# Starting credit of one on the direct-sum hand-off semaphores between the Scalar, Vector and Tensor engines

A Trainium2 kernel in raw Bass, reviewed for correctness before it was run.

## The reference

~~~python
import numpy as np
import jax
import jax.numpy as jnp
def _softmax(x, axis=-1):
    return jax.nn.softmax(x, axis=axis)
def _gelu(x):
    return jax.nn.gelu(x, approximate=True)
def _silu(x):
    return jax.nn.silu(x)
def _sigmoid(x):
    return jax.nn.sigmoid(x)
def _layernorm(x, axis=-1, eps=1e-05):
    m = jnp.mean(x, axis=axis, keepdims=True)
    v = jnp.var(x, axis=axis, keepdims=True)
    return (x - m) / jnp.sqrt(v + eps)
def _scatter_add(tgt, idx, src, axis=0):
    return tgt.at[idx].add(src)
def _segment_sum(src, seg, n):
    return jax.ops.segment_sum(src, seg, n)
kernel_name = 'mk_dlrm_tower_d1_rec_r8_7016a3'
def setup_inputs(seed: int=0):
    np.random.seed(seed)
    _w = jnp.asarray
    def _rec_inputs():
        import jax
        import jax.numpy as jnp
        _tk = jax.random.key(seed)
        dense_ctx = jax.random.normal(jax.random.fold_in(_tk, 190), (1024, 16), jnp.float32)
        ids = jnp.stack([jax.random.randint(jax.random.fold_in(_tk, 200 + f), (1024,), 0, v, jnp.int32) for f, v in enumerate([1250, 1000, 12500, 1250, 125000, 12500, 1250, 1250, 1250, 1250, 1000, 1250, 1000, 125000, 1000, 125000, 1250, 1250, 12500, 125000, 12500, 12500, 1250, 1000, 1250, 1000, 1250, 125000, 12500, 1000, 1000, 1000, 12500, 1250, 1250, 125000, 125000, 1250, 1000])], axis=1)
        tbl_0 = 0.05 * jax.random.normal(jax.random.fold_in(_tk, 500 + 0), (1250, 16), jnp.float32)
        tbl_1 = 0.05 * jax.random.normal(jax.random.fold_in(_tk, 500 + 1), (1000, 16), jnp.float32)
        tbl_2 = 0.05 * jax.random.normal(jax.random.fold_in(_tk, 500 + 2), (12500, 16), jnp.float32)
        tbl_3 = 0.05 * jax.random.normal(jax.random.fold_in(_tk, 500 + 3), (1250, 16), jnp.float32)
        tbl_4 = 0.05 * jax.random.normal(jax.random.fold_in(_tk, 500 + 4), (125000, 16), jnp.float32)
        tbl_5 = 0.05 * jax.random.normal(jax.random.fold_in(_tk, 500 + 5), (12500, 16), jnp.float32)
        tbl_6 = 0.05 * jax.random.normal(jax.random.fold_in(_tk, 500 + 6), (1250, 16), jnp.float32)
        tbl_7 = 0.05 * jax.random.normal(jax.random.fold_in(_tk, 500 + 7), (1250, 16), jnp.float32)
        tbl_8 = 0.05 * jax.random.normal(jax.random.fold_in(_tk, 500 + 8), (1250, 16), jnp.float32)
        tbl_9 = 0.05 * jax.random.normal(jax.random.fold_in(_tk, 500 + 9), (1250, 16), jnp.float32)
        tbl_10 = 0.05 * jax.random.normal(jax.random.fold_in(_tk, 500 + 10), (1000, 16), jnp.float32)
        tbl_11 = 0.05 * jax.random.normal(jax.random.fold_in(_tk, 500 + 11), (1250, 16), jnp.float32)
        tbl_12 = 0.05 * jax.random.normal(jax.random.fold_in(_tk, 500 + 12), (1000, 16), jnp.float32)
        tbl_13 = 0.05 * jax.random.normal(jax.random.fold_in(_tk, 500 + 13), (125000, 16), jnp.float32)
        tbl_14 = 0.05 * jax.random.normal(jax.random.fold_in(_tk, 500 + 14), (1000, 16), jnp.float32)
        tbl_15 = 0.05 * jax.random.normal(jax.random.fold_in(_tk, 500 + 15), (125000, 16), jnp.float32)
        tbl_16 = 0.05 * jax.random.normal(jax.random.fold_in(_tk, 500 + 16), (1250, 16), jnp.float32)
        tbl_17 = 0.05 * jax.random.normal(jax.random.fold_in(_tk, 500 + 17), (1250, 16), jnp.float32)
        tbl_18 = 0.05 * jax.random.normal(jax.random.fold_in(_tk, 500 + 18), (12500, 16), jnp.float32)
        tbl_19 = 0.05 * jax.random.normal(jax.random.fold_in(_tk, 500 + 19), (125000, 16), jnp.float32)
        tbl_20 = 0.05 * jax.random.normal(jax.random.fold_in(_tk, 500 + 20), (12500, 16), jnp.float32)
        tbl_21 = 0.05 * jax.random.normal(jax.random.fold_in(_tk, 500 + 21), (12500, 16), jnp.float32)
        tbl_22 = 0.05 * jax.random.normal(jax.random.fold_in(_tk, 500 + 22), (1250, 16), jnp.float32)
        tbl_23 = 0.05 * jax.random.normal(jax.random.fold_in(_tk, 500 + 23), (1000, 16), jnp.float32)
        tbl_24 = 0.05 * jax.random.normal(jax.random.fold_in(_tk, 500 + 24), (1250, 16), jnp.float32)
        tbl_25 = 0.05 * jax.random.normal(jax.random.fold_in(_tk, 500 + 25), (1000, 16), jnp.float32)
        tbl_26 = 0.05 * jax.random.normal(jax.random.fold_in(_tk, 500 + 26), (1250, 16), jnp.float32)
        tbl_27 = 0.05 * jax.random.normal(jax.random.fold_in(_tk, 500 + 27), (125000, 16), jnp.float32)
        tbl_28 = 0.05 * jax.random.normal(jax.random.fold_in(_tk, 500 + 28), (12500, 16), jnp.float32)
        tbl_29 = 0.05 * jax.random.normal(jax.random.fold_in(_tk, 500 + 29), (1000, 16), jnp.float32)
        tbl_30 = 0.05 * jax.random.normal(jax.random.fold_in(_tk, 500 + 30), (1000, 16), jnp.float32)
        tbl_31 = 0.05 * jax.random.normal(jax.random.fold_in(_tk, 500 + 31), (1000, 16), jnp.float32)
        tbl_32 = 0.05 * jax.random.normal(jax.random.fold_in(_tk, 500 + 32), (12500, 16), jnp.float32)
        tbl_33 = 0.05 * jax.random.normal(jax.random.fold_in(_tk, 500 + 33), (1250, 16), jnp.float32)
        tbl_34 = 0.05 * jax.random.normal(jax.random.fold_in(_tk, 500 + 34), (1250, 16), jnp.float32)
        tbl_35 = 0.05 * jax.random.normal(jax.random.fold_in(_tk, 500 + 35), (125000, 16), jnp.float32)
        tbl_36 = 0.05 * jax.random.normal(jax.random.fold_in(_tk, 500 + 36), (125000, 16), jnp.float32)
        tbl_37 = 0.05 * jax.random.normal(jax.random.fold_in(_tk, 500 + 37), (1250, 16), jnp.float32)
        tbl_38 = 0.05 * jax.random.normal(jax.random.fold_in(_tk, 500 + 38), (1000, 16), jnp.float32)
        _rk = jax.random.fold_in(_tk, 7)
        W_top1 = 0.0606339 * jax.random.normal(jax.random.fold_in(_tk, 801), (272, 512), jnp.float32)
        W_top2 = 0.0441942 * jax.random.normal(jax.random.fold_in(_tk, 802), (512, 256), jnp.float32)
        W_top3 = 0.0625 * jax.random.normal(jax.random.fold_in(_tk, 803), (256, 1), jnp.float32)
        b_top1 = jnp.zeros((512,), jnp.float32)
        b_top2 = jnp.zeros((256,), jnp.float32)
        return (dense_ctx, ids, tbl_0, tbl_1, tbl_2, tbl_3, tbl_4, tbl_5, tbl_6, tbl_7, tbl_8, tbl_9, tbl_10, tbl_11, tbl_12, tbl_13, tbl_14, tbl_15, tbl_16, tbl_17, tbl_18, tbl_19, tbl_20, tbl_21, tbl_22, tbl_23, tbl_24, tbl_25, tbl_26, tbl_27, tbl_28, tbl_29, tbl_30, tbl_31, tbl_32, tbl_33, tbl_34, tbl_35, tbl_36, tbl_37, tbl_38, W_top1, b_top1, W_top2, b_top2, W_top3)
    dense_ctx, ids, tbl_0, tbl_1, tbl_2, tbl_3, tbl_4, tbl_5, tbl_6, tbl_7, tbl_8, tbl_9, tbl_10, tbl_11, tbl_12, tbl_13, tbl_14, tbl_15, tbl_16, tbl_17, tbl_18, tbl_19, tbl_20, tbl_21, tbl_22, tbl_23, tbl_24, tbl_25, tbl_26, tbl_27, tbl_28, tbl_29, tbl_30, tbl_31, tbl_32, tbl_33, tbl_34, tbl_35, tbl_36, tbl_37, tbl_38, W_top1, b_top1, W_top2, b_top2, W_top3 = _rec_inputs()
    def _L0_rec_setup():
        import jax, jax.numpy as jnp
        import numpy as np
        B, F0, D = (256, 39, 16)
        LAYER_SIZES = [128, 128, 128]
        key = jax.random.key(seed)
        ks = jax.random.split(key, 1 + 2 * len(LAYER_SIZES))
        inputs = jax.random.normal(ks[0], (B, F0, D), dtype=jnp.float32)
        out = {'inputs': inputs}
        field_nums = [F0]
        for i, size in enumerate(LAYER_SIZES):
            fk = field_nums[-1]
            fan_in = F0 * fk
            scale = np.sqrt(2.0 / (fan_in + size)).astype(np.float32)
            out[f'w{i}'] = jax.random.normal(ks[1 + 2 * i], (F0, fk, size), dtype=jnp.float32) * scale
            out[f'b{i}'] = jnp.zeros((size,), dtype=jnp.float32)
            field_nums.append(size // 2)
        return out
    _L0_rec_all = _L0_rec_setup()
    _L0_rec_in = {k: v for k, v in _L0_rec_all.items() if k in ('w0', 'w1', 'w2', 'b0', 'b1', 'b2')}
    del _L0_rec_all
    return {'dense_ctx': dense_ctx, 'ids': ids, 'tbl_0': tbl_0, 'tbl_1': tbl_1, 'tbl_2': tbl_2, 'tbl_3': tbl_3, 'tbl_4': tbl_4, 'tbl_5': tbl_5, 'tbl_6': tbl_6, 'tbl_7': tbl_7, 'tbl_8': tbl_8, 'tbl_9': tbl_9, 'tbl_10': tbl_10, 'tbl_11': tbl_11, 'tbl_12': tbl_12, 'tbl_13': tbl_13, 'tbl_14': tbl_14, 'tbl_15': tbl_15, 'tbl_16': tbl_16, 'tbl_17': tbl_17, 'tbl_18': tbl_18, 'tbl_19': tbl_19, 'tbl_20': tbl_20, 'tbl_21': tbl_21, 'tbl_22': tbl_22, 'tbl_23': tbl_23, 'tbl_24': tbl_24, 'tbl_25': tbl_25, 'tbl_26': tbl_26, 'tbl_27': tbl_27, 'tbl_28': tbl_28, 'tbl_29': tbl_29, 'tbl_30': tbl_30, 'tbl_31': tbl_31, 'tbl_32': tbl_32, 'tbl_33': tbl_33, 'tbl_34': tbl_34, 'tbl_35': tbl_35, 'tbl_36': tbl_36, 'tbl_37': tbl_37, 'tbl_38': tbl_38, 'W_top1': W_top1, 'b_top1': b_top1, 'W_top2': W_top2, 'b_top2': b_top2, 'W_top3': W_top3, 'L0_rec_w0': _L0_rec_in['w0'], 'L0_rec_w1': _L0_rec_in['w1'], 'L0_rec_w2': _L0_rec_in['w2'], 'L0_rec_b0': _L0_rec_in['b0'], 'L0_rec_b1': _L0_rec_in['b1'], 'L0_rec_b2': _L0_rec_in['b2']}
def reference(dense_ctx, ids, tbl_0, tbl_1, tbl_2, tbl_3, tbl_4, tbl_5, tbl_6, tbl_7, tbl_8, tbl_9, tbl_10, tbl_11, tbl_12, tbl_13, tbl_14, tbl_15, tbl_16, tbl_17, tbl_18, tbl_19, tbl_20, tbl_21, tbl_22, tbl_23, tbl_24, tbl_25, tbl_26, tbl_27, tbl_28, tbl_29, tbl_30, tbl_31, tbl_32, tbl_33, tbl_34, tbl_35, tbl_36, tbl_37, tbl_38, W_top1, b_top1, W_top2, b_top2, W_top3, L0_rec_w0, L0_rec_w1, L0_rec_w2, L0_rec_b0, L0_rec_b1, L0_rec_b2):
    import jax
    import jax.numpy as jnp
    def _L0_rec_ref(inputs, w0, w1, w2, b0, b1, b2):
        import jax, jax.numpy as jnp
        import numpy as np
        B, F0, D = (256, 39, 16)
        LAYER_SIZES = [128, 128, 128]
        x0 = inputs
        xk = inputs
        params = [(w0, b0), (w1, b1), (w2, b2)]
        n_layers = len(params)
        direct = []
        for idx, (W, b) in enumerate(params):
            z = jnp.einsum('bhd,bkd,hks->bsd', x0, xk, W) + b[None, :, None]
            z = jax.nn.relu(z)
            if idx != n_layers - 1:
                half = z.shape[1] // 2
                xk = z[:, :half, :]
                direct.append(z[:, half:, :])
            else:
                direct.append(z)
        logit = jnp.sum(jnp.concatenate(direct, axis=1), axis=-1)
        return logit
    e = jnp.stack([tbl_0[ids[:, 0]], tbl_1[ids[:, 1]], tbl_2[ids[:, 2]], tbl_3[ids[:, 3]], tbl_4[ids[:, 4]], tbl_5[ids[:, 5]], tbl_6[ids[:, 6]], tbl_7[ids[:, 7]], tbl_8[ids[:, 8]], tbl_9[ids[:, 9]], tbl_10[ids[:, 10]], tbl_11[ids[:, 11]], tbl_12[ids[:, 12]], tbl_13[ids[:, 13]], tbl_14[ids[:, 14]], tbl_15[ids[:, 15]], tbl_16[ids[:, 16]], tbl_17[ids[:, 17]], tbl_18[ids[:, 18]], tbl_19[ids[:, 19]], tbl_20[ids[:, 20]], tbl_21[ids[:, 21]], tbl_22[ids[:, 22]], tbl_23[ids[:, 23]], tbl_24[ids[:, 24]], tbl_25[ids[:, 25]], tbl_26[ids[:, 26]], tbl_27[ids[:, 27]], tbl_28[ids[:, 28]], tbl_29[ids[:, 29]], tbl_30[ids[:, 30]], tbl_31[ids[:, 31]], tbl_32[ids[:, 32]], tbl_33[ids[:, 33]], tbl_34[ids[:, 34]], tbl_35[ids[:, 35]], tbl_36[ids[:, 36]], tbl_37[ids[:, 37]], tbl_38[ids[:, 38]]], axis=1)
    z = _L0_rec_ref(e, L0_rec_w0, L0_rec_w1, L0_rec_w2, L0_rec_b0, L0_rec_b1, L0_rec_b2)
    z = z.reshape(z.shape[0], -1)
    h = jnp.concatenate([z, dense_ctx], axis=1)
    h = jnp.maximum(h @ W_top1 + b_top1, 0.0)
    h = jnp.maximum(h @ W_top2 + b_top2, 0.0)
    y = h @ W_top3
    return y
_drawn_inputs = setup_inputs
def setup_inputs(seed=0):
    import zlib
    import numpy as np
    out = dict(_drawn_inputs(seed))
    spreads = {'b_top1': (0.0, 2.0),
     'b_top2': (0.0, 2.0),
     'L0_rec_b0': (0.0, 0.34),
     'L0_rec_b1': (0.0, 0.535),
     'L0_rec_b2': (0.0, 0.8)}
    factors = {'tbl_0': 8.0,
     'tbl_1': 8.0,
     'tbl_2': 8.0,
     'tbl_3': 8.0,
     'tbl_4': 8.0,
     'tbl_5': 8.0,
     'tbl_6': 8.0,
     'tbl_7': 8.0,
     'tbl_8': 8.0,
     'tbl_9': 8.0,
     'tbl_10': 8.0,
     'tbl_11': 8.0,
     'tbl_12': 8.0,
     'tbl_13': 8.0,
     'tbl_14': 8.0,
     'tbl_15': 8.0,
     'tbl_16': 8.0,
     'tbl_17': 8.0,
     'tbl_18': 8.0,
     'tbl_19': 8.0,
     'tbl_20': 8.0,
     'tbl_21': 8.0,
     'tbl_22': 8.0,
     'tbl_23': 8.0,
     'tbl_24': 8.0,
     'tbl_25': 8.0,
     'tbl_26': 8.0,
     'tbl_27': 8.0,
     'tbl_28': 8.0,
     'tbl_29': 8.0,
     'tbl_30': 8.0,
     'tbl_31': 8.0,
     'tbl_32': 8.0,
     'tbl_33': 8.0,
     'tbl_34': 8.0,
     'tbl_35': 8.0,
     'tbl_36': 8.0,
     'tbl_37': 8.0,
     'tbl_38': 8.0,
     'L0_rec_w0': 8.0,
     'L0_rec_w1': 6.24,
     'L0_rec_w2': 4.552,
     'dense_ctx': 8.0}
    for name, (base, spread) in spreads.items():
        noise = np.random.default_rng([zlib.crc32(name.encode()), seed]).standard_normal(out[name].shape)
        drawn = base * np.exp(spread * noise) if base else spread * noise
        out[name] = jnp.asarray(drawn.astype(out[name].dtype))
    for name, factor in factors.items():
        out[name] = (out[name] * factor).astype(out[name].dtype)
    return out
~~~

## The kernel before

This version passed the check below.

~~~python
from contextlib import ExitStack
import concourse.bass as bass
from concourse import mybir
F32 = mybir.dt.float32
I32 = mybir.dt.int32
ALU = mybir.AluOpType
ACT = mybir.ActivationFunctionType
AX_X = mybir.AxisListType.X
P = 128
FIELDS = 39
DIM = 16
BATCH = 1024
SIZE = 128
HALF = SIZE // 2
TILE = 1024
SAMPLES = TILE // DIM
TILES = BATCH // SAMPLES
BANK = 512
NB = TILE // BANK
GROUPS = P // FIELDS
GP = GROUPS * FIELDS
SLOTS = -(-SAMPLES // GROUPS)
LAST_SLOTS = SAMPLES - (GROUPS - 1) * SLOTS
ROTATIONS = FIELDS // 2 + 1
C0 = -(-ROTATIONS // GROUPS)
C0_ROWS = [FIELDS * min(GROUPS, ROTATIONS - GROUPS * c) for c in range(C0)]
C1 = -(-FIELDS // 2)
C1_ROWS = [HALF * min(2, FIELDS - 2 * c) for c in range(C1)]
PAIR = 2
PAIRS0 = -(-C0 // PAIR)
PAIRS1 = -(-C1 // PAIR)
PAIRS_TILE = PAIRS0 + 2 * PAIRS1
RING = 3
SPREAD = 4
SPREADS = -(-C1 // SPREAD)
PREP = PAIRS0 + PAIRS1
assert PAIRS_TILE % RING == 0
H1 = 512
H2 = 256
CTX = 16
M1 = H1 // P
M2 = H2 // P
NH = BATCH // BANK
def tower(nc, table, ids, offsets, ctx_t, w0a, w0b, w1, w2, b0, b1, b2, wt1, bt1, wt2, bt2, wt3, out):
    with ExitStack() as ctx:
        def sb(name, shape, dt=F32):
            return ctx.enter_context(nc.sbuf_tensor(name, shape, dt))
        def sem(name):
            return ctx.enter_context(nc.semaphore(name))
        x0_dram = nc.dram_tensor("x0_rows", [TILES, 2 * FIELDS, TILE], F32, kind="Internal").ap()
        ids_sb = sb("ids_sb", [GP, TILES * SLOTS], I32)
        offsets_sb = sb("offsets_sb", [GP, SLOTS], I32)
        rows_sb = sb("rows_sb", [GP, SLOTS], I32)
        gathered = sb("gathered", [GP, SLOTS * DIM])
        x0_rep = sb("x0_rep", [GP, TILE])
        x0_rot = sb("x0_rot", [GP, C0, TILE])
        x0_spread = sb("x0_spread", [P, C1, TILE])
        prod = sb("prod", [P, RING, PAIR, TILE])
        x1 = sb("x1", [P, TILE])
        x2 = sb("x2", [P, TILE])
        direct01 = sb("direct01", [P, TILE])
        direct2 = sb("direct2", [P, TILE])
        w0_sb = sb("w0_sb", [GP, C0, SIZE])
        w0b_sb = sb("w0b_sb", [GP, C0, SIZE])
        w1_sb = sb("w1_sb", [P, C1, SIZE])
        w2_sb = sb("w2_sb", [P, C1, SIZE])
        b0_sb = sb("b0_sb", [P, 1])
        b1_sb = sb("b1_sb", [P, 1])
        b2_sb = sb("b2_sb", [P, 1])
        z = sb("z", [P, 2, BATCH])
        ctx_sb = sb("ctx_sb", [CTX, BATCH])
        wt1_sb = sb("wt1_sb", [P, 2, H1])
        wt1c_sb = sb("wt1c_sb", [CTX, H1])
        wt2_sb = sb("wt2_sb", [P, M1, H2])
        wt3_sb = sb("wt3_sb", [P, M2])
        bt1_sb = sb("bt1_sb", [P, M1])
        bt2_sb = sb("bt2_sb", [P, M2])
        h1 = x0_spread[:, 0:M1, :]
        h2 = x0_spread[:, M1:M1 + M2, :]
        y = x0_spread[0:1, M1 + M2, :]
        ps = ctx.enter_context(nc.psum_tensor("ps", [P, 8, BANK], F32))
        ps0, ps1, ps2 = (ps[:, NB * i:NB * i + NB, :] for i in range(3))
        ids_loaded = sem("ids_loaded")
        rows_ready = sem("rows_ready")
        rows_seen = sem("rows_seen")
        tile_gathered = sem("tile_gathered")
        x0_written = sem("x0_written")
        rep_loaded = sem("rep_loaded")
        rot_loaded = sem("rot_loaded")
        spread_loaded = [sem(f"spread_loaded{i}") for i in range(SPREADS)]
        w0_zeroed = sem("w0_zeroed")
        w0_loaded = sem("w0_loaded")
        w0_ready = sem("w0_ready")
        w1_loaded = sem("w1_loaded")
        w2_loaded = sem("w2_loaded")
        biases_loaded = sem("biases_loaded")
        top_loaded = sem("top_loaded")
        prod_ready = sem("prod_ready")
        prod_used = sem("prod_used")
        x1_ready = sem("x1_ready")
        x2_ready = sem("x2_ready")
        direct0_ready = sem("direct0_ready")
        direct1_ready = sem("direct1_ready")
        direct2_ready = sem("direct2_ready")
        sum01_done = sem("sum01_done")
        sum2_done = sem("sum2_done")
        h1_done = sem("h1_done")
        h1_ready = sem("h1_ready")
        h2_done = sem("h2_done")
        h2_ready = sem("h2_ready")
        y_done = sem("y_done")
        y_ready = sem("y_ready")
        out_written = sem("out_written")
        def end0(tile):
            return PREP + (tile - 1) * PAIRS_TILE + PAIRS0
        def end1(tile):
            return PREP + tile * PAIRS_TILE
        def end2(tile):
            return end0(tile + 1) + PAIRS1
        block = ctx.enter_context(nc.Block())
        @block.gpsimd
        def _(pool):
            pool.wait_ge(ids_loaded, 32)
            def gather_tile(t):
                nc.gpsimd.tensor_tensor(rows_sb[:], ids_sb[:, bass.ds(t * SLOTS, SLOTS)], offsets_sb[:],
                                        ALU.add).then_inc(rows_ready, 1)
                pool.wait_ge(rows_ready, t + 1)
                pool.sem_inc(rows_seen, 1)
                for j in range(SLOTS):
                    nc.gpsimd.indirect_dma_start(
                        gathered[:, DIM * j:DIM * (j + 1)], None, table[:, :],
                        bass.IndirectOffsetOnAxis(ap=rows_sb[:, j:j + 1], axis=0),
                    ).then_inc(tile_gathered, 16)
                pool.wait_ge(tile_gathered, 16 * SLOTS * (t + 1))
                for r in range(GROUPS):
                    n = DIM * (SLOTS if r < GROUPS - 1 else LAST_SLOTS)
                    src = gathered[FIELDS * r:FIELDS * (r + 1), 0:n]
                    for twice in range(2):
                        dst = bass.AP(tensor=x0_dram.tensor,
                                      offset=t * (2 * FIELDS * TILE) + (twice * FIELDS * TILE + r * SLOTS * DIM),
                                      ap=[[TILE, FIELDS], [1, n]])
                        pool.dma_start(dst, src).then_inc(x0_written, 16)
                pool.wait_ge(x0_written, 16 * 2 * GROUPS * (t + 1))
            with pool.Fori(0, TILES) as t:
                gather_tile(t)
        @block.sync
        def _(sp):
            sp.dma_start(ids_sb[:], ids).then_inc(ids_loaded, 16)
            sp.dma_start(offsets_sb[:], offsets).then_inc(ids_loaded, 16)
            for g in range(GROUPS):
                n = -(-(ROTATIONS - g) // GROUPS)
                rows = slice(FIELDS * g, FIELDS * (g + 1))
                sp.dma_start(w0_sb[rows, 0:n, :], w0a[g::GROUPS].rearrange("c i s -> i c s")).then_inc(w0_loaded, 16)
            sp.wait_ge(w0_zeroed, 1)
            for g in range(GROUPS):
                n = -(-(ROTATIONS - g) // GROUPS)
                rows = slice(FIELDS * g, FIELDS * (g + 1))
                first = 1 if g == 0 else 0
                sp.dma_start(w0b_sb[rows, first:n, :],
                             w0b[g + GROUPS * first::GROUPS].rearrange("c i s -> i c s")).then_inc(w0_loaded, 16)
            def x0_rows(t, first, pattern):
                return bass.AP(tensor=x0_dram.tensor, offset=t * (2 * FIELDS * TILE) + first * TILE, ap=pattern)
            def load_rotations(t):
                sp.wait_ge(x0_written, 16 * 2 * GROUPS * (t + 1))
                for g in range(GROUPS):
                    rows = slice(FIELDS * g, FIELDS * (g + 1))
                    n = -(-(ROTATIONS - g) // GROUPS)
                    sp.dma_start(x0_rep[rows, :], x0_rows(t, 0, [[TILE, FIELDS], [1, TILE]])).then_inc(rep_loaded, 16)
                    sp.dma_start(x0_rot[rows, 0:n, :],
                                 x0_rows(t, g, [[TILE, FIELDS], [GROUPS * TILE, n], [1, TILE]])).then_inc(rot_loaded, 16)
            def load_spread(t, i):
                c = SPREAD * i
                for g in range(2):
                    n = min(SPREAD, (FIELDS - g + 1) // 2 - c)
                    sp.dma_start(x0_spread[HALF * g:HALF * (g + 1), c:c + n, :],
                                 x0_rows(t, 2 * c + g, [[0, HALF], [2 * TILE, n], [1, TILE]])
                                 ).then_inc(spread_loaded[i], 16)
            load_rotations(0)
            for i in range(SPREADS):
                load_spread(0, i)
                if i == 0:
                    sp.dma_start(w1_sb[:, 0:C1 - 1, :],
                                 w1[0:(C1 - 1) * P, :].rearrange("(c p) s -> p c s", p=P)).then_inc(w1_loaded, 16)
                    sp.dma_start(w1_sb[0:HALF, C1 - 1, :], w1[(C1 - 1) * P:, :]).then_inc(w1_loaded, 16)
                    for b, b_sb in ((b0, b0_sb), (b1, b1_sb), (b2, b2_sb)):
                        sp.dma_start(b_sb[:], b.rearrange("(s a) -> s a", a=1)).then_inc(biases_loaded, 16)
            sp.dma_start(w2_sb[:, 0:C1 - 1, :],
                         w2[0:(C1 - 1) * P, :].rearrange("(c p) s -> p c s", p=P)).then_inc(w2_loaded, 16)
            sp.dma_start(w2_sb[0:HALF, C1 - 1, :], w2[(C1 - 1) * P:, :]).then_inc(w2_loaded, 16)
            for dst, src in ((ctx_sb[:], ctx_t),
                             (wt1_sb[:], wt1[0:2 * P, :].rearrange("(c p) n -> p c n", p=P)),
                             (wt1c_sb[:], wt1[2 * P:, :]),
                             (wt2_sb[:], wt2.rearrange("(c p) n -> p c n", p=P)),
                             (wt3_sb[:], wt3), (bt1_sb[:], bt1), (bt2_sb[:], bt2)):
                sp.dma_start(dst, src).then_inc(top_loaded, 16)
            with sp.Fori(0, TILES - 1) as t:
                sp.wait_ge(prod_ready, end1(t) - PAIRS1)
                load_rotations(t + 1)
                for i in range(SPREADS):
                    sp.wait_ge(prod_ready, end0(t + 1) + min(SPREAD // PAIR * (i + 1), PAIRS1))
                    load_spread(t + 1, i)
            sp.wait_ge(y_ready, NH)
            sp.dma_start(out.rearrange("b a -> a b"), y).then_inc(out_written, 16)
            sp.wait_ge(out_written, 16)
        @block.vector
        def _(dve):
            nc.vector.memset(w0b_sb[:, 0, :], 0.0).then_inc(w0_zeroed, 1)
            dve.wait_ge(w0_loaded, 16 * 2 * GROUPS)
            nc.vector.tensor_tensor(w0_sb[:, 0:C0 - 1, :], w0_sb[:, 0:C0 - 1, :], w0b_sb[:, 0:C0 - 1, :],
                                    ALU.add).then_inc(w0_ready, 1)
            rows = C0_ROWS[C0 - 1]
            nc.vector.tensor_tensor(w0_sb[0:rows, C0 - 1, :], w0_sb[0:rows, C0 - 1, :], w0b_sb[0:rows, C0 - 1, :],
                                    ALU.add).then_inc(w0_ready, 1)
            def runs(chunk_rows, pair):
                cs = list(range(PAIR * pair, min(PAIR * pair + PAIR, len(chunk_rows))))
                if len({chunk_rows[c] for c in cs}) == 1:
                    return [(0, cs[0], len(cs), chunk_rows[cs[0]])]
                return [(k, c, 1, chunk_rows[c]) for k, c in enumerate(cs)]
            def products(slot, pair, chunk_rows, left, right):
                for k, c, n, rows in runs(chunk_rows, pair):
                    last = nc.vector.tensor_tensor(prod[0:rows, slot, k:k + n, :], left(rows, c, n),
                                                   right(rows, c, n), ALU.mult)
                last.then_inc(prod_ready, 1)
            def same(x):
                return lambda rows, c, n: x[0:rows, :].unsqueeze(1).to_broadcast([rows, n, TILE])
            def chunks_of(x):
                return lambda rows, c, n: x[0:rows, c:c + n, :]
            def layer0(t, at, count):
                dve.wait_ge(rep_loaded, 16 * GROUPS * (t + 1))
                dve.wait_ge(rot_loaded, 16 * GROUPS * (t + 1))
                for q in range(PAIRS0):
                    if at + q >= RING:
                        dve.wait_ge(prod_used, count + (q + 1 - RING))
                    products((at + q) % RING, q, C0_ROWS, same(x0_rep), chunks_of(x0_rot))
            def layer12(t, at, count, x, after):
                for q in range(PAIRS1):
                    if x is x1 and PAIR * q % SPREAD == 0:
                        dve.wait_ge(spread_loaded[PAIR * q // SPREAD], 32 * (t + 1))
                    if at + q >= RING:
                        dve.wait_ge(prod_used, count + (q + 1 - RING))
                    products((at + q) % RING, q, C1_ROWS, chunks_of(x0_spread), same(x))
                    if q == 1:
                        after()
            def sum_dims(z_out, src):
                return nc.vector.tensor_reduce(z_out, src.rearrange("p (b d) -> p b d", d=DIM), AX_X, ALU.add)
            def sum01(t):
                dve.wait_ge(direct0_ready, t + 1)
                dve.wait_ge(direct1_ready, t + 1)
                sum_dims(z[:, 0, bass.ds(t * SAMPLES, SAMPLES)], direct01[:, :]).then_inc(sum01_done, 1)
            def sum2(t):
                dve.wait_ge(direct2_ready, t + 1)
                sum_dims(z[:, 1, bass.ds(t * SAMPLES, SAMPLES)], direct2[:, :]).then_inc(sum2_done, 1)
            layer0(0, 0, 0)
            dve.wait_ge(x1_ready, 2)
            layer12(0, PAIRS0, PAIRS0, x1, lambda: None)
            with dve.Fori(0, TILES - 1) as t:
                at = PREP
                layer0(t + 1, at, t * PAIRS_TILE + at)
                dve.wait_ge(x2_ready, 2 * (t + 1))
                at += PAIRS0
                layer12(t, at, t * PAIRS_TILE + at, x2, lambda: sum01(t))
                dve.wait_ge(x1_ready, 2 * (t + 2))
                at += PAIRS1
                layer12(t + 1, at, t * PAIRS_TILE + at, x1, lambda: sum2(t))
            last = TILES - 1
            dve.wait_ge(x2_ready, 2 * TILES)
            layer12(last, PREP + last * PAIRS_TILE, PREP + last * PAIRS_TILE, x2, lambda: sum01(last))
            sum2(last)
            for n in range(NH):
                dve.wait_ge(y_done, n + 1)
                nc.vector.tensor_copy(y[:, BANK * n:BANK * (n + 1)], ps[0:1, n, :]).then_inc(y_ready, 1)
        @block.tensor
        def _(pe):
            def layer(at, count, chunk_rows, w, out_ps):
                for q in range(-(-len(chunk_rows) // PAIR)):
                    pe.wait_ge(prod_ready, count + (q + 1))
                    for k in range(PAIR):
                        c = PAIR * q + k
                        if c >= len(chunk_rows):
                            continue
                        rows = chunk_rows[c]
                        for n in range(NB):
                            mm = nc.tensor.matmul(out_ps[:, n, :], w[0:rows, c, :],
                                                  prod[0:rows, (at + q) % RING, k, BANK * n:BANK * (n + 1)],
                                                  start=(c == 0), stop=(c == len(chunk_rows) - 1))
                    mm.then_inc(prod_used, 1)
            pe.wait_ge(w0_ready, 2)
            layer(0, 0, C0_ROWS, w0_sb, ps0)
            pe.wait_ge(w1_loaded, 32)
            layer(PAIRS0, PAIRS0, C1_ROWS, w1_sb, ps1)
            pe.wait_ge(w2_loaded, 32)
            with pe.Fori(0, TILES - 1) as t:
                at = PREP
                pe.wait_ge(direct0_ready, t + 1)
                layer(at, t * PAIRS_TILE + at, C0_ROWS, w0_sb, ps0)
                at += PAIRS0
                pe.wait_ge(direct2_ready, t)
                layer(at, t * PAIRS_TILE + at, C1_ROWS, w2_sb, ps2)
                at += PAIRS1
                pe.wait_ge(direct1_ready, t + 1)
                layer(at, t * PAIRS_TILE + at, C1_ROWS, w1_sb, ps1)
            pe.wait_ge(direct2_ready, TILES - 1)
            at = PREP + (TILES - 1) * PAIRS_TILE
            layer(at, at, C1_ROWS, w2_sb, ps2)
            pe.wait_ge(top_loaded, 16 * 7)
            pe.wait_ge(direct2_ready, TILES)
            pe.wait_ge(sum01_done, TILES)
            pe.wait_ge(sum2_done, TILES)
            for n in range(NH):
                cols = slice(BANK * n, BANK * (n + 1))
                for m in range(M1):
                    outs = slice(P * m, P * (m + 1))
                    nc.tensor.matmul(ps[:, M1 * n + m, :], wt1_sb[:, 0, outs], z[:, 0, cols], start=True, stop=False)
                    nc.tensor.matmul(ps[:, M1 * n + m, :], wt1_sb[:, 1, outs], z[:, 1, cols], start=False, stop=False)
                    nc.tensor.matmul(ps[:, M1 * n + m, :], wt1c_sb[:, outs], ctx_sb[:, cols],
                                     start=False, stop=True).then_inc(h1_done, 1)
            for n in range(NH):
                for m in range(M2):
                    pe.wait_ge(h1_ready, M1 * (n + 1))
                    for c in range(M1):
                        mm = nc.tensor.matmul(ps[:, M1 * n + m, :], wt2_sb[:, c, P * m:P * (m + 1)],
                                              h1[:, c, BANK * n:BANK * (n + 1)], start=(c == 0), stop=(c == M1 - 1))
                    mm.then_inc(h2_done, 1)
            for n in range(NH):
                pe.wait_ge(h2_ready, M2 * (n + 1))
                for c in range(M2):
                    mm = nc.tensor.matmul(ps[0:1, n, :], wt3_sb[:, c:c + 1], h2[:, c, BANK * n:BANK * (n + 1)],
                                          start=(c == 0), stop=(c == M2 - 1))
                mm.then_inc(y_done, 1)
        @block.scalar
        def _(act):
            def relu(dst, src, bias):
                return nc.scalar.activation(dst, src, ACT.Relu, bias=bias)
            def flat(out_ps, rows):
                return out_ps[rows, :, :].rearrange("p n c -> p (n c)")
            LOW, HIGH = slice(0, HALF), slice(HALF, SIZE)
            def split_outputs(t, end, out_ps, bias, x, x_ready, direct, direct_ready):
                act.wait_ge(prod_used, end)
                for half in (LOW, HIGH):
                    relu(x[half, :], flat(out_ps, LOW), bias[LOW, :]).then_inc(x_ready, 1)
                act.wait_ge(sum01_done, t)
                relu(direct, flat(out_ps, HIGH), bias[HIGH, :]).then_inc(direct_ready, 1)
            def outputs0(t, end):
                split_outputs(t, end, ps0, b0_sb, x1, x1_ready, direct01[LOW, :], direct0_ready)
            def outputs1(t):
                split_outputs(t, end1(t), ps1, b1_sb, x2, x2_ready, direct01[HIGH, :], direct1_ready)
            def outputs2(t, end):
                act.wait_ge(prod_used, end)
                act.wait_ge(sum2_done, t)
                relu(direct2[:, :], flat(ps2, slice(0, P)), b2_sb[:, :]).then_inc(direct2_ready, 1)
            act.wait_ge(biases_loaded, 16 * 3)
            outputs0(0, PAIRS0)
            outputs1(0)
            with act.Fori(0, TILES - 1) as t:
                outputs0(t + 1, end0(t + 1))
                outputs2(t, end2(t))
                outputs1(t + 1)
            outputs2(TILES - 1, end1(TILES - 1) + PAIRS1)
            act.wait_ge(top_loaded, 16 * 7)
            for n in range(NH):
                for m in range(M1):
                    act.wait_ge(h1_done, M1 * n + m + 1)
                    relu(h1[:, m, BANK * n:BANK * (n + 1)], ps[:, M1 * n + m, :], bt1_sb[:, m:m + 1]).then_inc(h1_ready, 1)
            for n in range(NH):
                for m in range(M2):
                    act.wait_ge(h2_done, M2 * n + m + 1)
                    relu(h2[:, m, BANK * n:BANK * (n + 1)], ps[:, M1 * n + m, :], bt2_sb[:, m:m + 1]).then_inc(h2_ready, 1)
def kernel(**inputs):
    import numpy as np
    import concourse.bacc as bacc
    from concourse.bass_utils import run_bass_kernel_spmd
    a = {k: np.asarray(v) for k, v in inputs.items()}
    tables = [a[f"tbl_{f}"] for f in range(FIELDS)]
    starts = np.cumsum([0] + [t.shape[0] for t in tables[:-1]]).astype(np.int32)
    sample = np.minimum(np.arange(GROUPS)[:, None] * SLOTS + np.arange(SLOTS)[None, :], SAMPLES - 1)
    ids = a["ids"].reshape(TILES, SAMPLES, FIELDS)[:, sample, :]
    ids = ids.transpose(1, 3, 0, 2).reshape(GP, TILES * SLOTS)
    offsets = np.broadcast_to(np.tile(starts, GROUPS)[:, None], (GP, SLOTS))
    i = np.arange(FIELDS)[None, :]
    k = (i + np.arange(ROTATIONS)[:, None]) % FIELDS
    w0 = a["L0_rec_w0"]
    host = {
        "table": np.concatenate(tables, axis=0),
        "ids": ids, "offsets": offsets,
        "ctx_t": a["dense_ctx"].T,
        "w0a": w0[i, k], "w0b": w0[k, i],
        "w1": a["L0_rec_w1"].reshape(FIELDS * HALF, SIZE),
        "w2": a["L0_rec_w2"].reshape(FIELDS * HALF, SIZE),
        "b0": a["L0_rec_b0"], "b1": a["L0_rec_b1"], "b2": a["L0_rec_b2"],
        "wt1": a["W_top1"], "bt1": a["b_top1"].reshape(M1, P).T,
        "wt2": a["W_top2"], "bt2": a["b_top2"].reshape(M2, P).T,
        "wt3": a["W_top3"].reshape(M2, P).T,
    }
    host = {k_: np.ascontiguousarray(v) for k_, v in host.items()}
    nc = bacc.Bacc("TRN2", target_bir_lowering=False, num_devices=1)
    args = [nc.dram_tensor(k_, v.shape, mybir.dt.from_np(v.dtype), kind="ExternalInput").ap() for k_, v in host.items()]
    args.append(nc.dram_tensor("out", (BATCH, 1), F32, kind="ExternalOutput").ap())
    tower(nc, *args)
    result = run_bass_kernel_spmd(nc, [host], core_ids=[0])
    return result.results[0]["out"]
~~~

## The change

The change gives `sum01_done`, `sum2_done` and `direct2_ready` one credit at kernel start, posted by the engine that owns each counter. Every threshold on those semaphores rises by one, so the "buffer is free" waits of the first tile ask for a real count of 1 instead of 0. The pipeline, buffers and arithmetic stay as they were, and each wait still stands for the same completed work.

~~~diff
--- before.py
+++ after.py
@@ -203,8 +203,10 @@
             sp.dma_start(out.rearrange("b a -> a b"), y).then_inc(out_written, 16)
             sp.wait_ge(out_written, 16)
         @block.vector
         def _(dve):
+            dve.sem_inc(sum01_done, 1)
+            dve.sem_inc(sum2_done, 1)
             nc.vector.memset(w0b_sb[:, 0, :], 0.0).then_inc(w0_zeroed, 1)
             dve.wait_ge(w0_loaded, 16 * 2 * GROUPS)
             nc.vector.tensor_tensor(w0_sb[:, 0:C0 - 1, :], w0_sb[:, 0:C0 - 1, :], w0b_sb[:, 0:C0 - 1, :],
                                     ALU.add).then_inc(w0_ready, 1)
@@ -247,9 +249,9 @@
                 dve.wait_ge(direct0_ready, t + 1)
                 dve.wait_ge(direct1_ready, t + 1)
                 sum_dims(z[:, 0, bass.ds(t * SAMPLES, SAMPLES)], direct01[:, :]).then_inc(sum01_done, 1)
             def sum2(t):
-                dve.wait_ge(direct2_ready, t + 1)
+                dve.wait_ge(direct2_ready, t + 2)
                 sum_dims(z[:, 1, bass.ds(t * SAMPLES, SAMPLES)], direct2[:, :]).then_inc(sum2_done, 1)
             layer0(0, 0, 0)
             dve.wait_ge(x1_ready, 2)
             layer12(0, PAIRS0, PAIRS0, x1, lambda: None)
@@ -293,20 +295,20 @@
                 at = PREP
                 pe.wait_ge(direct0_ready, t + 1)
                 layer(at, t * PAIRS_TILE + at, C0_ROWS, w0_sb, ps0)
                 at += PAIRS0
-                pe.wait_ge(direct2_ready, t)
+                pe.wait_ge(direct2_ready, t + 1)
                 layer(at, t * PAIRS_TILE + at, C1_ROWS, w2_sb, ps2)
                 at += PAIRS1
                 pe.wait_ge(direct1_ready, t + 1)
                 layer(at, t * PAIRS_TILE + at, C1_ROWS, w1_sb, ps1)
-            pe.wait_ge(direct2_ready, TILES - 1)
+            pe.wait_ge(direct2_ready, TILES)
             at = PREP + (TILES - 1) * PAIRS_TILE
             layer(at, at, C1_ROWS, w2_sb, ps2)
             pe.wait_ge(top_loaded, 16 * 7)
-            pe.wait_ge(direct2_ready, TILES)
-            pe.wait_ge(sum01_done, TILES)
-            pe.wait_ge(sum2_done, TILES)
+            pe.wait_ge(direct2_ready, TILES + 1)
+            pe.wait_ge(sum01_done, TILES + 1)
+            pe.wait_ge(sum2_done, TILES + 1)
             for n in range(NH):
                 cols = slice(BANK * n, BANK * (n + 1))
                 for m in range(M1):
                     outs = slice(P * m, P * (m + 1))
@@ -337,18 +339,19 @@
             def split_outputs(t, end, out_ps, bias, x, x_ready, direct, direct_ready):
                 act.wait_ge(prod_used, end)
                 for half in (LOW, HIGH):
                     relu(x[half, :], flat(out_ps, LOW), bias[LOW, :]).then_inc(x_ready, 1)
-                act.wait_ge(sum01_done, t)
+                act.wait_ge(sum01_done, t + 1)
                 relu(direct, flat(out_ps, HIGH), bias[HIGH, :]).then_inc(direct_ready, 1)
             def outputs0(t, end):
                 split_outputs(t, end, ps0, b0_sb, x1, x1_ready, direct01[LOW, :], direct0_ready)
             def outputs1(t):
                 split_outputs(t, end1(t), ps1, b1_sb, x2, x2_ready, direct01[HIGH, :], direct1_ready)
             def outputs2(t, end):
                 act.wait_ge(prod_used, end)
-                act.wait_ge(sum2_done, t)
+                act.wait_ge(sum2_done, t + 1)
                 relu(direct2[:, :], flat(ps2, slice(0, P)), b2_sb[:, :]).then_inc(direct2_ready, 1)
+            act.sem_inc(direct2_ready, 1)
             act.wait_ge(biases_loaded, 16 * 3)
             outputs0(0, PAIRS0)
             outputs1(0)
             with act.Fori(0, TILES - 1) as t:
~~~

## The check

The check is the build for the chip, then a run in the instruction-level simulator with its race detector on. The run must end, and the outputs must be finite and agree with the reference within bounds. The ways it can end:

A. it passes
B. a data race: two accesses to the same memory (SBUF, PSUM or DRAM) that nothing orders, a PSUM bank conflict among them
C. a semaphore race: a wait that different increments can meet, or an increment or clear that is not ordered with a wait and can change what the wait sees
D. deadlock or hang: instructions wait on each other for ever, whether the build finds the cycle, the simulator stops, or the run times out
E. NaN or inf turns up in an output or on the way
F. wrong values: finite, but they differ from the reference by more than the check allows
G. a read of memory that was never written or still holds another tile's data, or an access out of bounds
H. the build refuses the kernel: no space, an operand or instruction that the hardware rules do not allow, or a check of the builder such as low-precision accumulation
I. the chip stops the program with an error

## The review, before the run

Constants: TILES = 16, so the `Fori` loops on SP, DVE, PE and ACT run t = 0..14. PAIRS0 = 4, PAIRS1 = 10, PAIRS_TILE = 24 and PREP = 14. Only three semaphores change, so the first risk is a wait left at its old threshold, which would be one tile too weak, or one raised without its credit, which would hang.

**`sum01_done`.** The increments are `dve.sem_inc(sum01_done, 1)` and one per `sum01(t)`, 17 in all.
- ACT waits for `t + 1` in `split_outputs`. The calls outside the loop use tile 0 and need 1, which is the credit.
- In the loop the argument is `t + 1`, so the threshold is t + 2: the credit plus sums 0..t. That protects `direct01` from being overwritten before `sum01(t)` has read it.
- PE waits for `TILES + 1` = 17.

**`sum2_done`.** There is one credit plus 16 sums.
- `outputs2(t)` waits for t + 1, meaning sums 0..t-1 are done before `direct2` is rewritten.
- The last call, tile 15, needs 16: the credit plus `sum2(0..14)`, all issued inside the DVE loop.
- PE waits for 17.

**`direct2_ready`.** There is one credit from ACT plus 16 activations.
- DVE `sum2(t)` waits for `t + 2`, so activation t has finished.
- PE waits for `t + 1` before writing `ps2`. At t = 0 that is the credit and `ps2` is unused; afterwards `outputs2(t-1)` has drained the banks.
- After the loop PE needs 16, the credit plus tiles 0..14, and later 17 before the top layers reuse the banks.

No other wait names these three semaphores, so none was missed.

**Deadlock.** Both `dve.sem_inc` calls come first in the Vector block. `act.sem_inc(direct2_ready, 1)` comes before ACT's first wait. No credit depends on another engine.
- Trip 0: PE passes `direct0_ready >= 1`, then `direct2_ready >= 1`.
- ACT `outputs0(1)` needs `prod_used >= 18` and `sum01_done >= 2`. DVE issues `sum01(0)` at q == 1 of the x2 layer, once both direct halves are ready.
- `outputs2(0)` needs `prod_used >= 28`, which PE reaches after 14 + 4 + 10 pairs. `sum2(0)` then sees `direct2_ready` = 2.
- The cycle is the earlier one with both sides shifted by one.

**Semaphore ordering.** This is the place that deserves the least trust. The credits are sequencer increments, while later ones fire on engine completion. The Trainium skill's PSUM page warns that a sequencer increment does not prove earlier engine work finished. Here the credits stand for no earlier work.

The two kinds of increment are also separated by waits:
- `sum01(0)` needs `direct0_ready`, posted only after ACT passed `sum01_done >= 1`.
- `sum2(0)` needs `direct2_ready >= 2`, posted only after ACT passed `sum2_done >= 1`.
- `outputs2(0)` needs the w2 matmuls, which PE issues only after `direct2_ready >= 1`.

So a second increment cannot stand in for the credit. Each semaphore is incremented by one engine only, in program order.

**Builder.** `pool.sem_inc(rows_seen, 1)` was already accepted, and t + 2 in a register wait has a precedent in `2 * (t + 2)`. Counts reach only 17.

**Checked and unchanged.**
- `prod`: ring slots and `prod_used` thresholds are untouched.
- x1 and x2: `x1_ready`, `x2_ready` and the layer order are the same.
- `x0_rot`, `x0_rep`, `x0_spread`: the SP waits on `prod_ready` are the same.
- PSUM: `ps0`, `ps1` and `ps2` occupy banks 0–5. The top layers use all eight only after the final waits.
- `h1`, `h2` and `y` alias `x0_spread`. ACT writes `h1` and `h2` only after `h1_done`, DVE writes `y` only after `y_done`, and PE starts the top matmuls after all sums.
- Padding, partial chunks, gathers, shapes and numerics: no line differs.

Chances: A 94%, B 1%, C 2.5%, D 1%, E 0.2%, F 0.3%, G 0.2%, H 0.6%, I 0.2%.

Forecast: A

## The result

The version passed the check.

## Which parts matter

Each of these was run through the same check:

- the change without its part at lines 207 to 207 (from `nc.vector.memset(w0b_sb[:, 0, :], 0.0).then_inc(w0_zeroed, 1)`) of the kernel before: deadlocked ("DeadlockException: Deadlock detected! / simulate(): machine quiescent with 10 timeline(s) still parked — deadlock: /   core 0 I-1000: parked on DeviceAcquire { device: Engine { engine: DVE, component: WAIT_STAGE }, role: OTHER, parts: DeviceParts { mask: 65535, mode: 0 } }")
- the change without its part at lines 306 to 308 (from `pe.wait_ge(direct2_ready, TILES)`) of the kernel before: failed with a data race ("PsumBankConflict: PSUM bank conflict (core 0): PE WRITE(ps) and the earlier Activation READ(ps) both use PSUM bank 4, partitions 0-31, and nothing orders them: the earlier instruction is Activation instruction #112 and engine PE is only synchronized with Activation instructions through #111. Two engines may not access one 2048-byte PSUM bank within the same 32-partition quadrant at the same time, reads included and whether or not their bytes overlap (here partitions 0-127 on Activation and 0-127 on PE): the bank is one single-ported RAM per partition and")
- the change without its part at lines 341 to 351 (from `act.wait_ge(sum01_done, t)`) of the kernel before: failed with a data race ("RaceCondition: Single-core race (core 0) / WRITE(direct01) without proper synchronization with prior op READ(direct01) which is DVE instruction #25, but this WRITE is only synchronized with DVE instructions through #22. / Prior Instruction I-398 : DVE TensorReduce out=[dt.float32@z_set:R[DVE_tmp_403][[2048, 128], [1, 64]]] in=[dt.float32@direct01_set:[[1024, 128], [16, 64], [1, 16]]] op=AluOpType.add axis=AxisListType.X  update:S[sum01_done]++1")

## Why

The change adds one early increment to each of three counters and raises every wait on them by one. The two halves belong together: the runs with a part left out show missing credits failing and waits left at their old values failing.

**Credits without which the start hangs.** In code order, ACT's `split_outputs` has `act.wait_ge(sum01_done, t + 1)` before the activation that increments `direct0_ready`. PE has `pe.wait_ge(direct0_ready, t + 1)` at the head of its loop. DVE has `layer0(t + 1, ...)` before `sum01(t)`, the only other source of `sum01_done`.

Without `dve.sem_inc(sum01_done, 1)`, ACT waits for 1 in `outputs0(0)` and PE waits for `direct0_ready` >= 1 with `prod_used` at 4 + 10 = 14. DVE at q = 3 of `layer0(1)` needs 14 + (3 + 1 - 3) = 15, so it never reaches `sum01(0)`. That is the cycle. The run without the two DVE credits deadlocked; the one parked entry printed is waiting to acquire DVE's wait stage. In the full change both credits come first in the DVE block and depend on nothing.

**`direct01` reuse.** `sum01(t)` reads it and the next tile's `relu(direct, ...)` overwrites it. The order comes from `act.wait_ge(sum01_done, t + 1)`: for tile 1 this needs 2, the credit plus `sum01(0)`. With the old threshold the credit alone meets the wait.

The third run shows exactly that. Counting DVE work: one memset, two adds, 4 products of `layer0(0)` and 11 of the first `layer12` (its last pair splits in two) make 18. `layer0(1)` takes #19 to #22, two products follow, and `sum01(0)` is #25. The message names #25 as the unsynchronised read. It says ACT was synchronised only through #22, which is what `prod_used` >= `end0(1)` = 18 gives.

**PSUM at the tail.** `ps2` is banks 4 and 5. The first top layer writes bank `M1 * n + m`, so bank 4 at n = 1, m = 0. `pe.wait_ge(direct2_ready, TILES + 1)` needs 17, the credit plus all 16 activations; 16 leaves out the last one. `pe.wait_ge(sum2_done, TILES + 1)` gives the same order, since `sum2(15)` waits for that activation, so by the code both waits must be lowered to lose it.

Counting ACT activations: 6 before the loop and 15 × 7 in it make 111, so `outputs2(TILES - 1)` is #112. The second run, with all three tail waits lowered, reported a conflict on bank 4 with #112, PE being synchronised only through #111.

**Earlier reuse of `ps2`.** In the loop PE waits for `t + 1` and after it for `TILES`: the credit plus the activations of every tile before the one about to be written. A run with these left at the old values was not run. By the same count these waits would be met one tile early. The code has a second order, though: the w2 matmuls of tile t wait on `prod_ready` for products that DVE issues after `x2_ready` >= 2(t + 1), which `outputs1(t)` posts after `outputs2(t-1)` in ACT's order.

**Credit against real increments.** The first real `sum01_done` needs `direct0_ready`, posted after ACT passed its wait for the credit. The same holds for `sum2_done` through `direct2_ready`. The first real `direct2_ready` needs w2 matmuls that PE issues after its own wait. So no real increment can arrive in the credit's place.

**Not settled.** The left-out parts were groups. The first removed both DVE credits, and the second lowered three waits. The third lowered both ACT waits and removed ACT's credit. The need for `act.sem_inc(direct2_ready, 1)` therefore rests on the code. ACT's `sum2_done` wait was not tested alone; by the code `prod_used` >= `end2(t)` already counts products that DVE issues after `sum2(t-1)`, so for t >= 1 that wait repeats an existing order. In the third run PE's wait for 1 would also have had no credit, but the race was reported first.

## On a chip

The pass does not show real timing on a chip. The credits are sequencer increments, and the Trainium skill's PSUM page says such an increment does not prove that earlier engine work completed; by the code these credits stand for no earlier work, so that rule takes nothing from them. No chip run is shown.

## The review in hindsight

The forecast of A was right. The step that decided it was framing the risk in both directions: "a wait left at its old threshold, which would be one tile too weak, or one raised without its credit, which would hang." The runs with a part left out gave exactly these two outcomes: a deadlock without the DVE credits, and races with the old ACT thresholds and the old final PE thresholds.

The review then closed both directions with numbers. It listed every wait on the three semaphores, put the credits at the head of their blocks, and walked the first trip with `prod_used` at 18 and 28. It named the right protected object, `direct01`, as the one "overwritten before `sum01(t)` has read it". It also said that 17 on `direct2_ready` is needed "before the top layers reuse the banks".

Its care over whether a real increment could stand in for the credit rested on waits, not on program order alone. No real flaw appears in the argument.

## What to carry to other kernels

When a semaphore gets a starting credit, list every wait on it, in every engine and outside the loops, and check that each one rose by the same amount. A missed wait is met one step early and can become a race on the buffer or bank it guards, where no other wait gives the same order; a missed credit on a raised wait can close a cycle at the first trip. Check also that no real increment can stand in for the credit, and that the credit is posted before any wait of its owner that needs the credit to be met.
